# A change to a kernel

A Trainium2 kernel in raw Bass. Each change is traced through the code before it is run; then its result is given, and at the end why.

## The inputs

From the reference program:

~~~python
kernel_name = 'mk_gnn_ffn_d4_gnn_r16_c24d12'
~~~

The reference program's inputs, by name, type and shape:

~~~text
x: float32 [3125, 256]
src: int32 [53125]
dst: int32 [53125]
edge_attr_64: float32 [53125, 64]
edge_weight: float32 [53125]
L0_gnn_W: float32 [256, 256]
L0_gnn_b: float32 [256]
L0_gnn_a_src: float32 [1, 8, 32]
L0_gnn_a_trg: float32 [1, 8, 32]
L0_ffn_Wr: float32 [256, 8]
L0_ffn_br: float32 [8]
L0_ffn_W1: float32 [8, 256, 512]
L0_ffn_b1: float32 [8, 512]
L0_ffn_W2: float32 [8, 512, 256]
L0_ffn_b2: float32 [8, 256]
L0_ffn_gamma: float32 [256]
L0_ffn_beta: float32 [256]
L1_gnn_weight: float32 [256, 256]
L1_ffn_router_w1: float32 [256, 128]
L1_ffn_router_b1: float32 [128]
L1_ffn_router_w2: float32 [128, 6]
L1_ffn_router_b2: float32 [6]
L1_ffn_expert_w1: float32 [6, 256, 256]
L1_ffn_expert_b1: float32 [6, 256]
L1_ffn_expert_w2: float32 [6, 256, 256]
L1_ffn_expert_b2: float32 [6, 256]
L1_ffn_expert_w3: float32 [6, 256, 256]
L1_ffn_expert_b3: float32 [6, 256]
L2_gnn_W1: float32 [256, 256]
L2_gnn_b1: float32 [256]
L2_gnn_W2: float32 [256, 256]
L2_gnn_b2: float32 [256]
L2_gnn_W3: float32 [256, 256]
L2_gnn_b3: float32 [256]
L2_ffn_router_w: float32 [32, 256]
L2_ffn_router_b: float32 [32]
L2_ffn_W1: float32 [32, 256, 64]
L2_ffn_b1: float32 [32, 64]
L2_ffn_W2: float32 [32, 64, 256]
L2_ffn_b2: float32 [32, 256]
L3_gnn_W1: float32 [320, 256]
L3_gnn_b1: float32 [256]
L3_gnn_W2: float32 [256, 256]
L3_gnn_b2: float32 [256]
L3_gnn_Wg: float32 [320, 256]
L3_gnn_bg: float32 [256]
L3_gnn_gamma: float32 [256]
L3_gnn_beta: float32 [256]
L3_ffn_gamma: float32 [256]
L3_ffn_beta: float32 [256]
L3_ffn_Wr: float32 [256, 8]
L3_ffn_br: float32 [8]
L3_ffn_W1: float32 [8, 256, 512]
L3_ffn_b1: float32 [8, 512]
L3_ffn_W2: float32 [8, 512, 256]
L3_ffn_b2: float32 [8, 256]
~~~

## The kernel

This version passes the check below. Parts that the changes do not touch are left out, as marked.

~~~python
from contextlib import ExitStack
import concourse.bass as bass
from concourse import mybir
F32 = mybir.dt.float32
I32 = mybir.dt.int32
ALU = mybir.AluOpType
ACT = mybir.ActivationFunctionType
X = mybir.AxisListType.X
RMAX = bass.bass_isa.ReduceOp.max
P = 128
NT = 25
N = P * NT
REAL = 3125
LASTP = REAL - P * (NT - 1)
EC = 128
NCH = 416
ER = 4
D = 256
KD = D // 128
RING = 5
LOT = 8
# ... lines 22 to 30 left out
CW = N + 128
QUARTERS = ((0, 6), (6, 6), (12, 6), (18, 7))
CR = 8
CWID = 7 * P
ZC = CW // 8
# ... lines 36 to 39 left out
class Signal:
    def __init__(self, sem):
        self.sem = sem
        self.base = 0
    def at(self, n):
        return n + self.base
    def passed(self, n):
        self.base += n
class Signals:
    def __init__(self, sig):
        self.loaded = sig("loaded")
        self.chain = sig("chain")
        self.act_step = sig("act_step")
        self.pe_step = sig("pe_step")
        self.pool_step = sig("pool_step")
# ... lines 55 to 59 left out
        self.evicted = sig("evicted")
        self.xn_copied = sig("xn_copied")
        self.stored = sig("stored")
        self.used = sig("used")
        self.one_hot = sig("one_hot")
        self.agg_ready = sig("agg_ready")
# ... lines 66 to 70 left out
        self.y_ready = sig("y_ready")
        self.y_done = sig("y_done")
        self.pre_ready = sig("pre_ready")
        self.relu_done = sig("relu_done")
        self.gpre_done = sig("gpre_done")
        self.gate_done = sig("gate_done")
        self.core_ready = sig("core_ready")
        self.msg_done = sig("msg_done")
        self.edges_in = sig("edges_in")
        self.cleared = sig("cleared")
        self.runs_in = sig("runs_in")
        self.targets_stored = sig("targets_stored")
        self.sorted = sig("sorted")
        self.diagonal = sig("diagonal")
        self.var_ready = sig("var_ready")
# ... lines 86 to 91 stand in the diff
        self.steps = steps
        self.count = 0
    def mark(self, ins):
        self.count += 1
        ins.then_inc(self.steps.sem, 1)
    def wait(self):
        self.eng.wait_ge(self.steps.sem, self.steps.at(self.count))
class Carver:
    def __init__(self, flat):
        self.flat = flat
        self.used = 0
    def take(self, partitions, columns):
        self.used += columns
        return self.flat[0:partitions, self.used - columns:self.used]
def rounds(eng, count, body):
# ... lines 107 to 111 left out
def build_in(nc, io, out, ctx):
    def sb(name, shape, dt=F32, c=ctx):
        return c.enter_context(nc.sbuf_tensor(name, shape, dt))
    def sig(name):
        return Signal(ctx.enter_context(nc.semaphore(name)))
# ... lines 117 to 119 left out
    featT = sb("featT", [128, KD, N + EC])
    stage = sb("stage", [128, RING, 512])
    ident = sb("ident", [128, 128])
    iota = sb("iota", [EC, EC])
    ones = sb("ones", [128, 128])
    src_i = sb("src_i", [EC, NCH], I32)
    dloc = sb("dloc", [EC, NCH])
    ew = sb("ew", [EC, NCH])
    base_i = sb("base_i", [1, NCH // ER, ER], I32)
# ... lines 129 to 131 left out
    ps = ctx.enter_context(nc.psum_tensor("ps", [128, 8, 512], F32))
# ... lines 133 to 139 left out
    cell = sb("cell", [128, RUN], I32, early)
    times_seen = sb("times_seen", [128, RUN], F32, early)
    head = sb("head", [128, 1], F32, early)
# ... lines 143 to 149 left out
    reads = [0]
    def starts(eng, ns, m):
        reads[0] += 1
        regs = [eng.alloc_register(f"window{reads[0]}_{r}") for r in range(ER)]
        ns.load(regs, base_i[0:1, bass.ds(m, 1), :].rearrange("p a r -> p (a r)"))
        return [ns.snap(r, donate=True, min_val=0, max_val=N - 1) for r in regs]
    def dram(name, shape):
        return nc.dram_tensor(name, shape, F32).ap()
    t_att = dram("t_att", [N, AROW])
    t_tgt = dram("t_tgt", [N + EC, 2 * HEADS])
    t_row = dram("t_row", [N, D])
    t_dst = dram("t_dst", [128, RUN])
    t_cells = dram("t_cells", [N * CW + 128 * RUN, 1])
    t_count = t_cells[0:N * CW, :].rearrange("(s w) a -> s (w a)", w=CW)
# ... lines 164 to 183 left out
    def count_cells(dve):
        ch, c0 = g.sorted, sorted_by(len(merges))
# ... lines 186 to 188 left out
        dve.wait_ge(ch.sem, ch.at(c0))
        nc.vector.memset(again[:, 0:1], 0.0).then_inc(ch.sem, 1)
        nc.vector.memset(fresh[:, RUN - 1:RUN], 1.0).then_inc(ch.sem, 1)
        nc.vector.tensor_tensor(again[:, 1:RUN], found[:, 1:RUN], found[:, 0:RUN - 1], ALU.is_equal).then_inc(ch.sem, 1)
        nc.vector.tensor_tensor(fresh[:, 0:RUN - 1], found[:, 1:RUN], found[:, 0:RUN - 1], ALU.not_equal).then_inc(ch.sem, 1)
        dve.wait_ge(ch.sem, ch.at(c0 + 4))
        nc.vector.tensor_tensor_scan(times_seen[:], again, ones[:, 0:1].to_broadcast([128, RUN]), 0.0, ALU.mult, ALU.add).then_inc(ch.sem, 1)
        nc.vector.tensor_tensor(found, found, trash, ALU.subtract).then_inc(ch.sem, 1)
        dve.wait_ge(ch.sem, ch.at(c0 + 6))
        nc.vector.tensor_tensor(found, found, fresh, ALU.mult).then_inc(ch.sem, 1)
        dve.wait_ge(ch.sem, ch.at(c0 + 7))
        nc.vector.tensor_tensor(found, found, trash, ALU.add).then_inc(ch.sem, 1)
        dve.wait_ge(ch.sem, ch.at(c0 + 8))
# ... lines 202 to 214 left out
    def count_loops(dve, c0):
# ... lines 216 to 219 left out
        dve.wait_ge(ch.sem, ch.at(c0 + 1))
        nc.vector.tensor_scalar(near, number, 1.0 / (CW + 1), ROUND, ALU.mult, ALU.add).then_inc(ch.sem, 1)
        dve.wait_ge(ch.sem, ch.at(c0 + 2))
        nc.vector.tensor_scalar(near, near, ROUND, float(CW + 1), ALU.subtract, ALU.mult).then_inc(ch.sem, 1)
        dve.wait_ge(ch.sem, ch.at(c0 + 3))
        nc.vector.tensor_tensor(near, near, number, ALU.is_equal).then_inc(ch.sem, 1)
        dve.wait_ge(ch.sem, ch.at(c0 + 4))
        nc.vector.tensor_tensor(times_seen[:], times_seen[:], near, ALU.add).then_inc(ch.sem, 1)
    def write_loops(sp, first, tiles):
        with nc.allow_non_contiguous_dma(reason="one cell of each row"):
# ... lines 230 to 232 left out
        def _(pool):
            count_edges(pool, many)
    def normalize(tag, src, gamma=None, beta=None, to_xn=False, to_featT=False, table=None, scale=None, add_to_x=False, count=0):
        with ExitStack() as c:
            gb = sb(tag + "_gb", [P, 2, D], F32, c) if gamma is not None else None
            mean2, diff, m2, var, sd, rstd, mean = (small[:, k, :] for k in range(7))
            PRE = NT + 6
            PER = 2 if gamma is not None else 0
            LOT_STEPS = RING + 3
            with nc.Block() as block:
# ... lines 243 to 258 left out
                def _(dve):
# ... lines 260 to 272 left out
                    nc.vector.scalar_tensor_tensor(var, var, D / 4.0, m2, ALU.mult, ALU.add).then_inc(g.pool_step.sem, 1)
                    dve.wait_ge(g.pool_step.sem, g.pool_step.at(1))
                    nc.vector.tensor_scalar(var, var, 1.0 / D, EPS, ALU.mult, ALU.add).then_inc(ch.sem, 1)
                    dve.wait_ge(g.act_step.sem, g.act_step.at(1))
                    nc.vector.reciprocal(rstd, sd).then_inc(g.pool_step.sem, 1)
                    dve.wait_ge(g.pool_step.sem, g.pool_step.at(2))
                    if scale is not None:
                        nc.vector.tensor_tensor(rstd, rstd, scale[:], ALU.mult).then_inc(g.pool_step.sem, 1)
                        dve.wait_ge(g.pool_step.sem, g.pool_step.at(3))
# ... lines 282 to 304 left out
                    def add_lot(i, first):
                        c0 = PRE + LOT_STEPS * i
                        if not first:
                            dve.wait_ge(ch.sem, ch.at(c0))
# ... lines 309 to 313 left out
                        for q, op in ((0, ALU.mult), (1, ALU.add)):
                            dve.wait_ge(ch.sem, ch.at(c0 + RING + q))
                            nc.vector.tensor_tensor(lot, lot, gb[:, q:q + 1, :].to_broadcast([P, RING, D]), op).then_inc(ch.sem, 1)
                        dve.wait_ge(ch.sem, ch.at(c0 + RING + 2))
# ... lines 318 to 321 left out
                def _(act):
                    act.wait_ge(g.chain.sem, g.chain.at(PRE))
                    nc.scalar.activation(sd, var, ACT.Sqrt).then_inc(g.act_step.sem, 1)
                    def body(i, first):
                        for j in range(RING):
                            n = RING * i + j
                            if to_xn:
                                act.wait_ge(g.rows_ready.sem, g.rows_ready.at(n + 1))
                                nc.scalar.copy(xn[:, bass.ds(n, 1), :].rearrange("p a d -> p (a d)"), stage[0:P, j, 0:D]).then_inc(g.xn_copied.sem, 1)
                            if to_featT:
                                act.wait_ge(g.turned.sem, g.turned.at(n + 1))
                                nc.scalar.copy(featT[:, :, bass.ds(P * n, P)],
                                               ps[:, j, 0:KD * P].rearrange("p (k t) -> p k t", k=KD)).then_inc(g.evicted.sem, 1)
# ... lines 335 to 337 left out
                def _(pe):
                    def body(i, first):
                        for j in range(RING):
                            n = RING * i + j
                            pe.wait_ge(g.rows_ready.sem, g.rows_ready.at(n + 1))
                            if not first:
                                pe.wait_ge(g.evicted.sem, g.evicted.at(n - RING + 1))
# ... lines 345 to 382 left out
    def scales(dve, chain, i, done, offset=True, by=None):
# ... lines 384 to 411 left out
    def tiles(load, turn_weights, pe_ops, dve_ops, per, sp_rows=None, feat=featT, extra=False, count=0):
# ... lines 413 to 504 left out
    def begin(hst, own, shift, top, zeros, sums):
# ... lines 506 to 513 left out
        with ExitStack() as c:
# ... lines 515 to 521 left out
            part = sb("part", [128, 2], F32, c)
# ... lines 523 to 656 left out
                    act.dma_start(run_i[:, 1, :], io["dst_run"]).then_inc(g.runs_in.sem, 16)
# ... lines 658 to 744 left out
    def att_pass(own, hst, shift, top, sums, zeros):
        LOTS = AL
        with ExitStack() as c:
# ... lines 748 to 758 left out
            EB, AB, BANKS = 0, 2, 6
            t_flat = t_dst.rearrange("p r -> (p r)")
            with nc.Block() as block:
                @block.gpsimd
                def _(pool):
                    gathers(pool, t_att, rows, R, g.msg_done)
# ... lines 765 to 848 left out
                def _(act):
# ... lines 850 to 854 left out
                    def by_target(m, i, h, first):
# ... lines 856 to 861 left out
                        last.then_inc(g.evicted.sem, 1)
                        act.wait_ge(g.evicted.sem, g.evicted.at(m + 1))
                        nc.scalar.activation(lot, lot, ACT.Relu, bias=1.0, scale=-2.0).then_inc(g.turned.sem, 1)
                    def one_hots(m, i, h, first):
                        if not first:
                            act.wait_ge(g.agg_ready.sem, g.agg_ready.at(ER * (m - LOTS + 1)))
# ... lines 868 to 875 left out
                def _(pe):
# ... lines 877 to 884 left out
                    def products(m, i, h, first):
                        pe.wait_ge(g.one_hot.sem, g.one_hot.at(m + 1))
                        for j in range(ER):
# ... lines 888 to 894 left out
                            bank = AB + s % BANKS
                            for k in range(KD):
                                nc.tensor.matmul(ps[:, bank, k * EC:(k + 1) * EC], msg[:, s, k * 128:(k + 1) * 128], hot[:, s, :], start=True, stop=True)
                            nc.tensor.matmul(ps[0:EX, bank, KD * EC:KD * EC + EC], msg[:, s, D:D + EX], hot[:, s, :], start=True, stop=True).then_inc(g.agg_ready.sem, 1)
# ... lines 899 to 910 left out
    def edge_pass(tag, table, weight):
        with ExitStack() as c:
# ... lines 913 to 915 left out
            BANKS = 8
            with nc.Block() as block:
                @block.gpsimd
                def _(pool):
                    gathers(pool, table, rows, GR, g.agg_ready)
                @block.vector
                def _(dve):
                    nc.vector.memset(featT[:], 0.0).then_inc(g.added.sem, 1)
                    dve.wait_ge(g.added.sem, g.added.at(1))
                    def one_hots(m, i, h, first):
                        for j in range(ER):
                            nc.vector.tensor_scalar(hot[:, ER * h + j, :], iota[:], dloc[:, bass.ds(ER * m + j, 1)],
                                                    weight[:, bass.ds(ER * m + j, 1)], ALU.is_equal, ALU.mult).then_inc(g.one_hot.sem, 1)
                    def add(m, i, h, first):
                        for j, b in enumerate(starts(dve, nc.vector, m)):
                            n = ER * m + j
                            dve.wait_ge(g.agg_ready.sem, g.agg_ready.at(n + 1))
# ... lines 933 to 937 left out
                def _(pe):
                    def body(n, i, j, first):
# ... lines 940 to 946 left out
                        mm.then_inc(g.agg_ready.sem, 1)
# ... lines 948 to 964 left out
    def att_finish(sums, own, shift, top):
        with ExitStack() as c:
# ... lines 967 to 969 left out
            def use(dve, n, j, c0):
# ... lines 971 to 976 left out
                wait_chain(dve, c0 + 3)
                nc.vector.reciprocal(den[:, 1, :], den[:, 0, :]).then_inc(ch, 1)
                nc.vector.tensor_tensor(o[:, 1, :], o[:, 1, :], ps[0:P, j, 0:D], ALU.add).then_inc(ch, 1)
                wait_chain(dve, c0 + 5)
                nc.vector.tensor_tensor(o[:, 0, :].rearrange("p (h f) -> p f h", h=HEADS), by_head(o[:, 1, :]),
                                        den[:, 1, :].unsqueeze(1).to_broadcast([P, HF, HEADS]), ALU.mult).then_inc(ch, 1)
                wait_chain(dve, c0 + 6)
                nc.vector.tensor_tensor(tile_of(xres, n), tile_of(xres, n), o[:, 0, :], ALU.add).then_inc(ch, 1)
            flat = lambda t: t[:].rearrange("p t h -> p (t h)")
            with nc.Block() as block:
                @block.gpsimd
                def _(pool):
                    nc.gpsimd.partition_all_reduce(top[:, 1, 0:1], top[:, 0, 0:1], EC, RMAX).then_inc(g.pool_step.sem, 1)
                @block.vector
                def _(dve):
                    nc.vector.tensor_tensor(flat(own), flat(own), flat(shift), ALU.subtract).then_inc(g.chain.sem, 1)
                @block.scalar
                def _(act):
                    act.wait_ge(g.chain.sem, g.chain.at(1))
                    nc.scalar.activation(flat(own), flat(own), ACT.Exp)
                    act.wait_ge(g.pool_step.sem, g.pool_step.at(1))
                    nc.scalar.activation(flat(shift), flat(shift), ACT.Exp, bias=top[0:P, 1, 0:1], scale=-1.0).then_inc(g.act_step.sem, 1)
                @block.vector
                def _(dve):
                    dve.wait_ge(g.act_step.sem, g.act_step.at(1))
                    nc.vector.scalar_tensor_tensor(flat(shift), flat(shift), 1e-10, flat(own), ALU.mult, ALU.add)
# ... lines 1003 to 1006 left out
                def _(dve):
                    nc.vector.tensor_scalar(deg[:, 1, :], deg[:, 0, :], 1.0, None, ALU.add).then_inc(g.chain.sem, 1)
                    dve.wait_ge(g.act_step.sem, g.act_step.at(1))
                    nc.vector.reciprocal(dinv[:], deg[:, 0, :]).then_inc(g.chain.sem, 1)
                @block.scalar
                def _(act):
                    act.wait_ge(g.chain.sem, g.chain.at(1))
                    nc.scalar.activation(deg[:, 0, :], deg[:, 1, :], ACT.Sqrt).then_inc(g.act_step.sem, 1)
            g.chain.passed(2), g.act_step.passed(1)
    def finish_sums(rw1, rb1, rw2, rb2, rh, L, E, many):
        RH = 128
        AB, ABANKS, ZB, HB, LB = 0, 3, 3, 5, 7
        NL = 5
        AHEAD = 2 * RING
        with ExitStack() as c:
            w = sb("fs_w", [128, KD, D], F32, c)
            with nc.Block() as block:
                @block.gpsimd
                def _(pool):
                    count_edges(pool, many)
                @block.sync
                def _(sp):
                    sp.dma_start(w[:], halves(io["L1_gnn_weight"])).then_inc(g.loaded.sem, 16)
                    sp.dma_start(rw1[:], halves(io["L1_ffn_router_w1"])).then_inc(g.loaded.sem, 16)
                    sp.dma_start(rw2[:], io["L1_ffn_router_w2"]).then_inc(g.loaded.sem, 16)
                    sp.dma_start(rb2[:], io["L1_ffn_router_b2"].partition_broadcast(P)).then_inc(g.loaded.sem, 16)
                    with nc.allow_non_contiguous_dma(reason="128 numbers"):
                        sp.dma_start(rb1[:], io["L1_ffn_router_b1"].rearrange("(p a) -> p a", a=1)).then_inc(g.loaded.sem, 16)
                    store_rows(sp)
                @block.tensor
                def _(pe):
                    def weigh(t):
                        if t >= ABANKS:
                            pe.wait_ge(g.added.sem, g.added.at(t - ABANKS + 1))
                        for k in range(KD):
                            mm = nc.tensor.matmul(ps[:, AB + t % ABANKS, 0:D], featT[:, k, P * t:P * (t + 1)], w[:, k, :], start=(k == 0), stop=(k == KD - 1))
                        mm.then_inc(g.agg_ready.sem, 1)
                    def hidden(t):
                        pe.wait_ge(g.evicted.sem, g.evicted.at(t + 1))
                        if t >= 2:
                            pe.wait_ge(g.relu_done.sem, g.relu_done.at(t - 1))
                        for k in range(KD):
                            mm = nc.tensor.matmul(ps[:, HB + t % 2, 0:P], rw1[:, k, :], featT[:, k, P * t:P * (t + 1)], start=(k == 0), stop=(k == KD - 1))
                        mm.then_inc(g.hid_ready.sem, 1)
                    def logits(t):
                        pe.wait_ge(g.relu_done.sem, g.relu_done.at(t + 1))
# ... lines 1053 to 1066 left out
                def _(dve):
# ... lines 1068 to 1072 left out
                    for i in range(NLOT):
                        for t in lot_of(i):
                            dve.wait_ge(g.agg_ready.sem, g.agg_ready.at(t + 1))
# ... lines 1076 to 1085 left out
                def _(act):
                    def relu(t):
# ... lines 1088 to 1090 left out
                        nc.scalar.activation(rh[:, t % RING, :], ps[:, HB + t % 2, 0:P], ACT.Relu, bias=rb1[:]).then_inc(g.relu_done.sem, 1)
# ... lines 1092 to 1103 left out
        for s in (g.agg_ready, g.added, g.xn_copied, g.turned, g.evicted, g.hid_ready, g.relu_done, g.tile_ready):
            s.passed(NT)
        g.var_ready.passed(NLOT), g.sd_ready.passed(NLOT)
    def convolutions():
        LAYERS = 3
        NQ = len(QUARTERS)
        SP_LOT = 5
        LOADS = NT * NQ + NT // SP_LOT
        with ExitStack() as c:
            other = sb("cv_other", [P, NT, D], F32, c)
# ... lines 1114 to 1121 stand in the diff
                return feats[l % 2]
            def part(q, half):
                t0, nt = QUARTERS[q]
                wide = min(nt * P, REAL - t0 * P)
                cut = (0, (wide + 1) // 2, wide)
                return slice(cut[half], cut[half + 1])
            def bank(q, k, half):
                return 4 * (q % 2) + 2 * k + half
            def tile_bank(q, i):
# ... lines 1131 to 1146 stand in the diff
                            sp.wait_ge(g.used.sem, g.used.at(n - CR + 1))
                        sp.dma_start(dst, src).then_inc(wload[n % CR].sem, 16)
                    for l in range(LAYERS):
                        for q, (t0, nt) in enumerate(QUARTERS):
                            if q == 1:
# ... lines 1152 to 1164 stand in the diff
                        n = load_number(l, q, s)
                        pe.wait_ge(wload[n % CR].sem, wload[n % CR].at(16 * (n // CR + 1)))
                        if l > 0 and q == 0:
# ... lines 1168 to 1184 stand in the diff
                                for k in range(KD):
# ... lines 1186 to 1205 stand in the diff
                        pe.wait_ge(g.evicted.sem, g.evicted.at(4 * (NQ * l + q + 1)))
                        if i >= 4:
                            pe.wait_ge(g.chain.sem, g.chain.at(2 * (n - 4) + 1))
                        t = QUARTERS[q][0] + i
                        for k in range(KD):
                            mm = nc.tensor.matmul(ps[:, tile_bank(q, i), 0:D], featT[:, k, t * P:(t + 1) * P], w[:, l, k, :], start=(k == 0), stop=(k == KD - 1))
                        mm.then_inc(g.y_ready.sem, 1)
                    for l in range(LAYERS):
                        for q in range(NQ):
                            before = (l, q - 1) if q > 0 else (l - 1, NQ - 1)
                            begin = 14 if q == 1 else 8
                            for s in range(NT):
# ... lines 1218 to 1259 stand in the diff
                                if n >= 4:
                                    dve.wait_ge(g.chain.sem, g.chain.at(2 * (n - 4) + 2))
                                if i == 0 and q == 0:
                                    dve.wait_ge(g.loaded.sem, g.loaded.at(32 * (l + 1)))
                                nc.vector.scalar_tensor_tensor(h[:, n % 4, :], ps[:, tile_bank(q, i), 0:D], dinv[:, t:t + 1], b[:, l, :], ALU.mult, ALU.add).then_inc(g.chain.sem, 1)
                                dve.wait_ge(g.chain.sem, g.chain.at(2 * n + 1))
                                if l < LAYERS - 1:
                                    nc.vector.tensor_scalar(source(l + 1)[:, t, :], h[:, n % 4, :], 0.0, dinv[:, t:t + 1], ALU.max, ALU.mult).then_inc(g.chain.sem, 1)
                                else:
                                    nc.vector.tensor_tensor(xres[:, t, :], xres[:, t, :], h[:, n % 4, :], ALU.add).then_inc(g.chain.sem, 1)
# ... lines 1270 to 1277 stand in the diff
            y = sb("cp_y", [P, YR, RING, D], F32, c)
            w = sb("cp_w", [128, KD, 2 * D], F32, c)
            b = sb("cp_b", [P, 2 * D], F32, c)
            h = sb("cp_h", [P, RING, 2 * D], F32, c)
            ZB, HB, HBANKS = 0, 2, 6
            NL = 4
            with nc.Block() as block:
                @block.gpsimd
                def _(pool):
                    for t in range(NT):
                        nc.gpsimd.indirect_dma_start(out=y[:, t // RING, t % RING, :], out_offset=None, in_=t_slot,
                                                     in_offset=bass.IndirectOffsetOnAxis(ap=place[:, 0, t:t + 1], axis=0)).then_inc(gath[t // RING].sem, 16)
                @block.sync
                def _(sp):
                    sp.dma_start(w[:, :, 0:D], halves(io["L3_gnn_W1"][0:D, :])).then_inc(g.loaded.sem, 16)
                    sp.dma_start(w[:, :, D:2 * D], halves(io["L3_gnn_Wg"][0:D, :])).then_inc(g.loaded.sem, 16)
                    sp.dma_start(b[:, 0:D], io["L3_gnn_b1"].partition_broadcast(P)).then_inc(g.loaded.sem, 16)
                    sp.dma_start(b[:, D:2 * D], io["L3_gnn_bg"].partition_broadcast(P)).then_inc(g.loaded.sem, 16)
                    for t in range(NT):
                        sp.wait_ge(g.hid_done.sem, g.hid_done.at(t + 1))
                        sp.dma_start(t_edge[P * t:P * (t + 1), :], h[:, t % RING, :]).then_inc(store[t % RING].sem, 16)
                    for j in range(RING):
                        sp.wait_ge(store[j].sem, store[j].at(16 * NLOT))
                @block.tensor
                def _(pe):
                    def project(t):
                        pe.wait_ge(g.evicted.sem, g.evicted.at(t + 1))
                        if t >= HBANKS:
                            pe.wait_ge(g.hid_done.sem, g.hid_done.at(t - HBANKS + 1))
                        for k in range(KD):
                            mm = nc.tensor.matmul(ps[:, HB + t % HBANKS, :], featT[:, k, P * t:P * (t + 1)], w[:, k, :], start=(k == 0), stop=(k == KD - 1))
# ... lines 1309 to 1316 left out
                def _(dve):
# ... lines 1318 to 1323 left out
                    for i in range(NLOT):
                        dve.wait_ge(gath[i].sem, gath[i].at(16 * RING))
                        for j, t in enumerate(lot_of(i)):
                            nc.vector.scalar_tensor_tensor(xres[:, t, :], y[:, i % YR, j, :], 0.0, xres[:, t, :], ALU.max, ALU.add).then_inc(g.used.sem, 1)
                        dve.wait_ge(g.used.sem, g.used.at(RING * (i + 1)))
# ... lines 1329 to 1339 left out
                def _(act):
                    for i in range(NLOT):
                        deviation(act, i, i)
                        for t in lot_of(i):
                            row_of(act, t, lambda t: xres[:, t, :], i)
                            if t >= 1:
                                turned_row(act, t - 1, ZB)
                    turned_row(act, NT - 1, ZB)
        g.chain.passed(marked.pop()), g.loaded.passed(16 * NL), g.used.passed(NT), g.hid_done.passed(NT), g.hid_ready.passed(NT)
        g.xn_copied.passed(NT), g.turned.passed(NT), g.evicted.passed(NT), g.var_ready.passed(NLOT), g.sd_ready.passed(NLOT), g.scaled.passed(NLOT)
# ... lines 1350 to 1353 left out
    def edge_gated(gb, gcol, bcol, wr, br):
        DE = 64
        GE = 2 * ER
        with ExitStack() as c:
# ... lines 1358 to 1369 left out
            with nc.Block() as block:
                @block.gpsimd
                def _(pool):
                    def offset(n):
                        t = (n - 2 * GE) // GE
                        if n % GE or not 0 <= t < NT:
                            return
                        if t == 0:
                            pool.wait_ge(g.experts_in.sem, g.experts_in.at(16 * NF))
                        nc.gpsimd.tensor_tensor(xres[:, t, :], xres[:, t, :], gb[:, 1, :], ALU.add)
                    gathers(pool, t_edge, rows, GE, g.gpre_done, beside=offset)
# ... lines 1381 to 1403 left out
                def _(pe):
# ... lines 1405 to 1423 left out
                    def core(n, i, j, first):
                        pe.wait_ge(g.relu_done.sem, g.relu_done.at(n + 1))
                        for k in range(KD):
                            mm = nc.tensor.matmul(ps[:, j, 0:D], rT[:, j, k, :], w2[:, k, :], start=(k == 0), stop=(k == KD - 1))
                        mm.then_inc(g.core_ready.sem, 1)
                    def agg(n, i, j, first):
# ... lines 1430 to 1434 left out
                        mm.then_inc(g.agg_ready.sem, 1)
                    steps(pe, NCH, GE, [(1, core), (3, turn_pre), (0, agg), (4, attr_products)])
                @block.scalar
                def _(act):
                    def relu(n, i, j, first):
                        act.wait_ge(g.tile_ready.sem, g.tile_ready.at(n + 1))
                        if not first:
                            act.wait_ge(g.core_ready.sem, g.core_ready.at(n - GE + 1))
                        nc.scalar.activation(rT[:, j], ps[:, j, 0:KD * EC].rearrange("p (k t) -> p k t", k=KD), ACT.Relu).then_inc(g.relu_done.sem, 1)
                    def gate(n, i, j, first):
                        act.wait_ge(g.gpre_done.sem, g.gpre_done.at(n + 1))
                        nc.scalar.activation(pre[:, j, D:2 * D], pre[:, j, D:2 * D], ACT.Sigmoid).then_inc(g.gate_done.sem, 1)
                    def one_hots(n, i, j, first):
                        if not first:
                            act.wait_ge(g.agg_ready.sem, g.agg_ready.at(n - GE + 1))
# ... lines 1450 to 1457 left out
                def _(dve):
                    nc.vector.memset(featT[:, :, N:N + EC], 0.0).then_inc(g.added.sem, 1)
# ... lines 1460 to 1468 left out
                    def biased(n, i, j, first):
                        dve.wait_ge(g.core_ready.sem, g.core_ready.at(n + 1))
                        if not first:
                            dve.wait_ge(g.agg_ready.sem, g.agg_ready.at(n - GE + 1))
                        nc.vector.tensor_tensor(msg[:, j, :], ps[:, j, 0:D], b2[:], ALU.add).then_inc(g.msg_done.sem, 1)
                    def gated(n, i, j, first):
                        s = j
                        dve.wait_ge(g.msg_done.sem, g.msg_done.at(2 * n + 1))
                        dve.wait_ge(g.gate_done.sem, g.gate_done.at(n + 1))
                        nc.vector.tensor_tensor(msg[:, s, :], msg[:, s, :], pre[:, s, D:2 * D], ALU.mult).then_inc(g.msg_done.sem, 1)
                    def add(n, i, j, first):
# ... lines 1480 to 1482 left out
                        dve.wait_ge(g.agg_ready.sem, g.agg_ready.at(n + 1))
# ... lines 1484 to 1494 left out
    def finish_gated(gb, gcol, bcol, wr, br, L, E):
        with ExitStack() as c:
            part = sb("fg_part", [P, RING, D], F32, c)
            ZB, LB = 5, 7
            with nc.Block() as block:
                @block.sync
                def _(sp):
                    store_rows(sp)
                @block.tensor
                def _(pe):
# ... lines 1505 to 1510 left out
                    def logits(t):
                        pe.wait_ge(g.evicted.sem, g.evicted.at(t + 1))
# ... lines 1513 to 1523 left out
                    logits(NT - 1).then_inc(g.y_ready.sem, 1)
# ... lines 1525 to 1633 left out
            def _(act):
                for at, ap in marks:
                    act.wait_ge(ch.sem, ch.at(at))
                    nc.scalar.activation(ap, ap, ACT.Exp).then_inc(g.act_step.sem, 1)
# ... lines 1638 to 1644 left out
            def _(sp):
                sp.dma_start(w, halves(io["L2_ffn_router_w"])).then_inc(g.loaded.sem, 16)
                sp.dma_start(bias, io["L2_ffn_router_b"].partition_broadcast(P)).then_inc(g.loaded.sem, 16)
                store_rows(sp)
# ... lines 1649 to 1685 left out
            def _(act):
                deviation(act, 0, 0)
                for i in range(NLOT):
                    if i + 1 < NLOT:
                        deviation(act, i + 1, i + 1)
                    for t in lot_of(i):
                        turned_row(act, t, ZB)
# ... lines 1693 to 1788 left out
                def _(sp):
                    with nc.allow_non_contiguous_dma(reason="bias columns"):
                        for d, s in loads:
                            sp.dma_start(d, s).then_inc(g.experts_in.sem, 16)
                    for s in store:
                        sp.wait_ge(s.sem, s.at(16 * NLOT))
                @block.gpsimd
                def _(pool):
                    count_edges(pool, many)
# ... lines 1798 to 1882 left out
    def expert_tiles(E, TS, take_row, put_row, expert, leads, LD, hidden, last, every=0, affine=None, wake=0):
# ... lines 1884 to 1896 left out
        def tile_experts(eng, ns, l):
            known = []
            def of(n, j):
                if j == leads[l]:
                    reads[0] += 1
                    regs = [eng.alloc_register(f"expert{reads[0]}_{r}") for r in range(LOT)]
# ... lines 1903 to 1911 left out
        with nc.Block() as block:
# ... lines 1913 to 1936 left out
            def _(sp):
                def weights_in(l):
                    expert_of = tile_experts(sp, nc.sync, l)
                    def f(n, i, j, first):
                        e = expert_of(n, j)
                        if not (first and j < R):
                            sp.wait_ge(product[l].sem, product[l].at(n - R + 1))
                        sp.dma_start(w[l][:, j % R], hidden[l][1][bass.ds(e, 1)].rearrange("e (k p) f -> p (e k) f", p=128)).then_inc(wload[R * l + j % R].sem, 16)
                    return f
                steps(sp, TS, RI, [(leads[l], weights_in(l)) for l in range(NH)])
            @block.tensor
            def _(pe):
# ... lines 1949 to 1958 left out
                def multiply(l):
                    wide = hidden[l][0]
# ... lines 1961 to 1985 left out
            def _(act):
# ... lines 1987 to 1991 left out
                def rectify(l):
                    wide, column, func = hidden[l][0], hidden[l][2], hidden[l][3]
# ... lines 1994 to 2012 left out
            def _(dve):
# ... lines 2014 to 2021 left out
                def rectify(l):
                    wide, column = hidden[l][0], hidden[l][2]
# ... lines 2024 to 2052 left out
    def load_back(sp, y, picks, lots=range(NLOT)):
# ... lines 2054 to 2073 left out
            def _(sp):
                load_back(sp, y, 2)
                for i in range(NLOT):
                    sp.wait_ge(g.used.sem, g.used.at(2 * RING * (i + 1)))
                    sp.dma_start(result[i * RING * P:(i + 1) * RING * P, :].rearrange("(t p) d -> p t d", p=P), xres[:, RING * i:RING * (i + 1), :]).then_inc(g.loaded.sem, 16)
                sp.wait_ge(g.loaded.sem, g.loaded.at(16 * NLOT))
            @block.vector
            def _(dve):
                for i in range(NLOT):
                    add_back(dve, i, y, pw)
# ... lines 2084 to 2089 left out
                def _(pool):
                    count_edges(pool, RUN)
                @block.sync
                def _(sp):
                    load_back(sp, y, 2)
                @block.vector
                def _(dve):
                    chain = Chain(dve, g.chain)
                    for i in range(NLOT):
                        add_back(dve, i, y, pw)
                        dve.wait_ge(g.used.sem, g.used.at(2 * RING * (i + 1)))
                        moments(chain, i, lambda t: xres[:, t, :])
                        scales(dve, chain, i, i, by=dinv)
                    marked.append(chain.count)
                @block.scalar
                def _(act):
                    for i in range(NLOT):
                        deviation(act, i, i)
                        for t in lot_of(i):
                            row_of(act, t, lambda t: xres[:, t, :], i)
# ... lines 2110 to 2131 left out
                def _(sp):
                    sp.dma_start(wr[:], halves(io["L0_ffn_Wr"])).then_inc(g.loaded.sem, 16)
                    sp.dma_start(br[:], io["L0_ffn_br"].partition_broadcast(P)).then_inc(g.loaded.sem, 16)
                @block.vector
                def _(dve):
                    nc.vector.tensor_reduce(mean[:, :, P:P + 1], featT[:, :, 0:REAL], X, ALU.add).then_inc(g.chain.sem, 1)
                    wait_chain(dve, 1)
                    nc.vector.tensor_scalar(mean[:, :, P:P + 1], mean[:, :, P:P + 1], 1.0 / REAL, None, ALU.mult).then_inc(g.chain.sem, 1)
                    wait_chain(dve, 2)
                    nc.vector.tensor_copy(mean[:, :, 0:P], mean[:, :, P:P + 1].to_broadcast([128, KD, P])).then_inc(g.chain.sem, 1)
                    dve.wait_ge(g.turned.sem, g.turned.at(1))
                    nc.vector.tensor_tensor(L[:, 0, :], ps[0:P, 0, 0:E], br[:], ALU.add).then_inc(g.chain.sem, 1)
                @block.tensor
                def _(pe):
                    pe.wait_ge(g.loaded.sem, g.loaded.at(32))
                    pe.wait_ge(g.chain.sem, g.chain.at(3))
                    for k in range(KD):
                        mm = nc.tensor.matmul(ps[0:P, 0, 0:E], mean[:, k, 0:P], wr[:, k, :], start=(k == 0), stop=(k == KD - 1))
                    mm.then_inc(g.turned.sem, 1)
# ... lines 2151 to 2155 left out
                def _(sp):
                    for j in range(2):
                        r = nc.sync.value_load(pick[0:1, j:j + 1], min_val=0, max_val=E - 1)
                        sp.dma_start(w1[:, j], io["L0_ffn_W1"][bass.ds(r, 1)].rearrange("e (k p) f -> p (e k) f", p=128)).then_inc(wload[j].sem, 16)
                        sp.dma_start(w2[:, j], io["L0_ffn_W2"][bass.ds(r, 1)].rearrange("e (k p) f -> p (e k) f", p=128)).then_inc(wload[j].sem, 16)
                        sp.dma_start(b1rows[:, j, :], io["L0_ffn_b1"][bass.ds(r, 1)].rearrange("e (f p) -> (e f) p", p=128)).then_inc(wload[j].sem, 16)
                        sp.dma_start(b2[:, j, :], io["L0_ffn_b2"][bass.ds(r, 1)].rearrange("e d -> (e d)").partition_broadcast(P)).then_inc(wload[j].sem, 16)
                @block.tensor
                def _(pe):
                    for j in range(2):
                        pe.wait_ge(wload[j].sem, wload[j].at(64))
                        mm = nc.tensor.transpose(ps[:, 0, 4 * j:4 * j + 4], b1rows[:, j, :], ident[0:4, 0:4])
                    mm.then_inc(g.turned.sem, 1)
                @block.vector
                def _(dve):
                    dve.wait_ge(g.turned.sem, g.turned.at(1))
                    nc.vector.tensor_copy(b1[:].rearrange("p e f -> p (e f)"), ps[:, 0, 0:8])
                    nc.vector.tensor_scalar(bias[:], b2[:, 0, :], pw[:, 0, :], None, ALU.mult).then_inc(g.chain.sem, 1)
                    wait_chain(dve, 1)
                    nc.vector.scalar_tensor_tensor(bias[:], b2[:, 1, :], pw[:, 1, :], bias[:], ALU.mult, ALU.add)
                    for j in range(2):
                        nc.vector.tensor_scalar(w2[:, j], w2[:, j], pw[:, j, :], None, ALU.mult)
# ... lines 2178 to 2183 left out
    def ffn1():
        E, RH = 6, 128
        TS = 2 * NT + E - 1
        with ExitStack() as c:
# ... lines 2188 to 2209 left out
            column = lambda b: lambda e, k: b[:, bass.ds(e, 1), k]
# ... lines 2211 to 2309 left out
    arrays, io = {}, {}
# ... lines 2311 to 2324 left out
        io[name] = nc.dram_tensor("in_" + name, a.shape, _mybir.dt.from_np(a.dtype), kind="ExternalInput").ap()
# ... lines 2326 to 2333 left out
~~~

## The check

Each version is built for the chip and then run in the instruction-level simulator with its race detector on. The run must end, and the outputs must be finite and agree with the reference within bounds. A version can fail by a data race, a semaphore race, a deadlock, NaN or inf, wrong values, a read of memory that it has not written, or a refusal by the build. The simulator fills memory that was never written with NaN and refuses most reads of bytes that still belong to an earlier tile. The race detector takes semaphore waits and drains, with what follows from them, as order. Queue order serves between TensorE's matmuls and transposes, except in the row-tile case below; on another engine it does not order a compute instruction's write after an earlier compute instruction's read, whatever the distance. It also counts as data races, when nothing orders them, two engines on one PSUM bank and 32-partition quadrant, reads included; two matmuls from different row tiles of one tiling mode into one bank and quadrant; and two Pool instructions in which different Q7 cores both read or both write the same 16 partitions, the cores being counted from each operand's start partition. A wait on an engine's compute instruction covers its earlier compute instructions. Most reads of SBUF or PSUM bytes last written under another tensor's name are refused, padding included.

## Change 1, to the kernel above

~~~diff
--- before.py
+++ after.py
@@ -86,6 +86,10 @@
         self.sd_ready = sig("sd_ready")
         self.scaled = sig("scaled")
         self.experts_in = sig("experts_in")
+        self.heads_in = sig("heads_in")
+        self.table_clear = sig("table_clear")
+        self.head_added = sig("head_added")
+        self.shared_kept = sig("shared_kept")
 class Chain:
     def __init__(self, eng, steps):
         self.eng = eng
@@ -1114,8 +1118,8 @@
             cells = sb("cv_cells", [128, CR, CWID], F32, c)
             w = sb("cv_w", [128, LAYERS, KD, D], F32, c)
             b = sb("cv_b", [P, LAYERS, D], F32, c)
-            own_head = sb("cv_head", [128, N], F32, c)
-            shared = sb("cv_shared", [128, 2, D], F32, c)
+            heads = sb("cv_heads", [1, 128 // ER, ER], I32, c)
+            shared = sb("cv_shared", [128, KD, 128], F32, c)
             h = sb("cv_h", [P, 4, D], F32, c)
             feats = (xn, other)
             def source(l):
@@ -1131,16 +1135,29 @@
                 return 4 * (q % 2) + i % 4
             def tile_number(l, q, i):
                 return NT * l + QUARTERS[q][0] + i
-            def part_number(l, q, k, half):
-                return 4 * (NQ * l + q) + 2 * k + half
+            SHARED_AT = NT - 4
+            def head_columns(eng, ns, m):
+                reads[0] += 1
+                regs = [eng.alloc_register(f"head{reads[0]}_{r}") for r in range(ER)]
+                ns.load(regs, heads[0:1, bass.ds(m, 1), :].rearrange("p a r -> p (a r)"))
+                return [ns.snap(r, donate=True, min_val=0, max_val=REAL) for r in regs]
             def load_number(l, q, s):
-                return LOADS * l + NT * q + (NT // SP_LOT if q > 0 else 0) + s
+                if q == 0:
+                    return LOADS * l + s + (NT // SP_LOT if s >= SHARED_AT else 0)
+                return LOADS * l + NT * q + NT // SP_LOT + s
+            def shared_load_number(l, m):
+                return LOADS * l + SHARED_AT + m
             with nc.Block() as block:
                 @block.gpsimd
                 def _(pool):
-                    nc.gpsimd.iota(own_head[:], [[1, N]], base=0, channel_multiplier=0, allow_small_or_imprecise_dtypes=True).then_inc(g.pool_step.sem, 1)
+                    for l in range(LAYERS):
+                        if l > 0:
+                            pool.wait_ge(g.y_ready.sem, g.y_ready.at(NT * l))
+                        nc.gpsimd.memset(featT[:, :, 0:N], 0.0).then_inc(g.table_clear.sem, 1)
                 @block.sync
                 def _(sp):
+                    with nc.allow_non_contiguous_dma(reason="128 numbers"):
+                        sp.dma_start(heads[:].rearrange("a m r -> a (m r)"), io["dst_run"][:, 0:1].rearrange("p a -> a p")).then_inc(g.heads_in.sem, 16)
                     sp.wait_ge(counted.sem, counted.at(16 * RUN))
                     def load(n, dst, src):
                         if n >= CR:
@@ -1152,13 +1169,12 @@
                                 sp.dma_start(w[:, l], halves(io[f"L2_gnn_W{l + 1}"])).then_inc(g.loaded.sem, 16)
                                 sp.dma_start(b[:, l, :], io[f"L2_gnn_b{l + 1}"].partition_broadcast(P)).then_inc(g.loaded.sem, 16)
                             for s in range(NT):
+                                for m in range(NT // SP_LOT if q == 0 and s == SHARED_AT else 0):
+                                    n = shared_load_number(l, m)
+                                    load(n, cells[:, n % CR, 0:SP_LOT * 128].rearrange("p (s r) -> p s r", s=SP_LOT),
+                                         t_count[SP_LOT * m * P:SP_LOT * (m + 1) * P, N:CW].rearrange("(s p) r -> p s r", p=P))
                                 n = load_number(l, q, s)
                                 load(n, cells[:, n % CR, 0:nt * P], t_count[s * P:(s + 1) * P, t0 * P:(t0 + nt) * P])
-                            if q == 0:
-                                for m in range(NT // SP_LOT):
-                                    n = load_number(l, 0, NT + m)
-                                    load(n, cells[:, n % CR, 0:SP_LOT * 128].rearrange("p (s r) -> p s r", s=SP_LOT),
-                                         t_count[SP_LOT * m * P:SP_LOT * (m + 1) * P, N:CW].rearrange("(s p) r -> p s r", p=P))
                 @block.tensor
                 def _(pe):
                     def products(l, q, s):
@@ -1168,17 +1184,17 @@
                             pe.wait_ge(g.chain.sem, g.chain.at(2 * (NT * (l - 1) + s + 1)))
                         for k in range(KD):
                             for half in range(2):
-                                if q == 1 and s == 0 and bank(q, k, half) == 7:
-                                    pe.wait_ge(g.relu_done.sem, g.relu_done.at(2 * l + 2))
+                                if q == 1 and s == 0 and k == 0 and half == 0:
+                                    pe.wait_ge(g.shared_kept.sem, g.shared_kept.at(l + 1))
                                 at = part(q, half)
                                 mm = nc.tensor.matmul(ps[:, bank(q, k, half), 0:at.stop - at.start], source(l)[:, s, k * 128:(k + 1) * 128],
-                                                      cells[:, n % CR, at], start=(s == 0), stop=False)
+                                                      cells[:, n % CR, at], start=(s == 0), stop=(s == NT - 1))
                         mm.then_inc(g.used.sem, 1)
                     def shared_products(l):
                         if l > 0:
-                            pe.wait_ge(g.chain.sem, g.chain.at(2 * tile_number(l - 1, NQ - 1, QUARTERS[NQ - 1][1] - 1) + 1))
+                            pe.wait_ge(g.chain.sem, g.chain.at(2 * NT * l))
                         for m in range(NT // SP_LOT):
-                            n = load_number(l, 0, NT + m)
+                            n = shared_load_number(l, m)
                             pe.wait_ge(wload[n % CR].sem, wload[n % CR].at(16 * (n // CR + 1)))
                             for r in range(SP_LOT):
                                 s = SP_LOT * m + r
@@ -1186,20 +1202,6 @@
                                     mm = nc.tensor.matmul(ps[:, 4 + k, 0:128], source(l)[:, s, k * 128:(k + 1) * 128],
                                                           cells[:, n % CR, r * 128:(r + 1) * 128], start=(s == 0), stop=(s == NT - 1))
                             mm.then_inc(g.used.sem, 1)
-                    def shared_turned(l):
-                        pe.wait_ge(g.relu_done.sem, g.relu_done.at(2 * l + 1))
-                        for k in range(KD):
-                            mm = nc.tensor.transpose(ps[:, 7, k * 128:(k + 1) * 128], shared[:, 0, k * 128:(k + 1) * 128], ident[:])
-                        mm.then_inc(g.core_ready.sem, 1)
-                    def close(l, q):
-                        c0 = QUARTERS[q][0] * P
-                        if l == 0 and q == 0:
-                            pe.wait_ge(g.gate_done.sem, g.gate_done.at(2))
-                        for k in range(KD):
-                            for half in range(2):
-                                at = part(q, half)
-                                nc.tensor.matmul(ps[:, bank(q, k, half), 0:at.stop - at.start], shared[:, 1, k * 128:(k + 1) * 128],
-                                                 own_head[:, c0 + at.start:c0 + at.stop], start=False, stop=True).then_inc(g.agg_ready.sem, 1)
                     def weigh(l, q, i):
                         n = tile_number(l, q, i)
                         pe.wait_ge(g.loaded.sem, g.loaded.at(32 * (l + 1)))
@@ -1218,42 +1220,46 @@
                                 if s == 0 and (l, q) != (0, 0) and (l, q) != (0, 1):
                                     bl, bq = (l, q - 2) if q > 1 else (l - 1, NQ + q - 2)
                                     pe.wait_ge(g.chain.sem, g.chain.at(2 * tile_number(bl, bq, QUARTERS[bq][1] - 1) + 1))
+                                if q == 0 and s == SHARED_AT:
+                                    shared_products(l)
                                 products(l, q, s)
-                                if q == 1 and s == 5:
-                                    close(l, 0)
                                 i = s - begin
                                 if before[0] >= 0 and 0 <= i < QUARTERS[before[1]][1]:
                                     weigh(before[0], before[1], i)
-                            if q == 0:
-                                shared_products(l)
-                                shared_turned(l)
-                            else:
-                                close(l, q)
                     for i in range(QUARTERS[NQ - 1][1]):
                         weigh(LAYERS - 1, NQ - 1, i)
                 @block.scalar
                 def _(act):
+                    for l in range(LAYERS):
+                        act.wait_ge(g.used.sem, g.used.at(shared_load_number(l, NT // SP_LOT - 1) + 1))
+                        if l > 0:
+                            act.wait_ge(g.head_added.sem, g.head_added.at(128 * l))
+                        nc.scalar.copy(shared[:], ps[:, 4:6, 0:128]).then_inc(g.shared_kept.sem, 1)
+                @block.vector
+                def _(dve):
+                    def add_heads(l):
+                        dve.wait_ge(g.table_clear.sem, g.table_clear.at(l + 1))
+                        dve.wait_ge(g.shared_kept.sem, g.shared_kept.at(l + 1))
+                        for m in range(128 // ER):
+                            for r, column in enumerate(head_columns(dve, nc.vector, m)):
+                                p = ER * m + r
+                                dve.wait_ge(g.head_added.sem, g.head_added.at(128 * l + p))
+                                at = featT[:, :, bass.ds(column, 1)]
+                                nc.vector.tensor_tensor(at, at, shared[:, :, p:p + 1], ALU.add).then_inc(g.head_added.sem, 1)
+                        dve.wait_ge(g.head_added.sem, g.head_added.at(128 * (l + 1)))
                     def keep(l, q):
                         c0 = QUARTERS[q][0] * P
+                        dve.wait_ge(g.used.sem, g.used.at(load_number(l, q, NT - 1) + 1))
                         for k in range(KD):
                             for half in range(2):
                                 at = part(q, half)
-                                act.wait_ge(g.agg_ready.sem, g.agg_ready.at(part_number(l, q, k, half) + 1))
-                                nc.scalar.copy(featT[:, k, c0 + at.start:c0 + at.stop], ps[:, bank(q, k, half), 0:at.stop - at.start]).then_inc(g.evicted.sem, 1)
+                                wide = featT[:, k, c0 + at.start:c0 + at.stop]
+                                nc.vector.tensor_tensor(wide, wide, ps[:, bank(q, k, half), 0:at.stop - at.start], ALU.add).then_inc(g.evicted.sem, 1)
+                    dve.wait_ge(g.heads_in.sem, g.heads_in.at(16))
                     for l in range(LAYERS):
-                        act.wait_ge(g.used.sem, g.used.at(load_number(l, 0, NT + NT // SP_LOT - 1) + 1))
-                        nc.scalar.copy(shared[:, 0, :].rearrange("p (k r) -> p k r", k=KD), ps[:, 4:6, 0:128]).then_inc(g.relu_done.sem, 1)
-                        act.wait_ge(g.core_ready.sem, g.core_ready.at(l + 1))
-                        nc.scalar.copy(shared[:, 1, :].rearrange("p (k f) -> p k f", k=KD), ps[:, 7, 0:KD * 128].rearrange("p (k f) -> p k f", k=KD)).then_inc(g.relu_done.sem, 1)
-                        for q in range(NQ):
+                        add_heads(l)
+                        for q, (t0, nt) in enumerate(QUARTERS):
                             keep(l, q)
-                @block.vector
-                def _(dve):
-                    nc.vector.memset(featT[:, :, REAL:N], 0.0).then_inc(g.gate_done.sem, 1)
-                    dve.wait_ge(g.pool_step.sem, g.pool_step.at(1))
-                    nc.vector.tensor_scalar(own_head[:], own_head[:], head[:], None, ALU.is_equal).then_inc(g.gate_done.sem, 1)
-                    for l in range(LAYERS):
-                        for q, (t0, nt) in enumerate(QUARTERS):
                             for i in range(nt):
                                 n, t = tile_number(l, q, i), t0 + i
                                 dve.wait_ge(g.y_ready.sem, g.y_ready.at(n + 1))
@@ -1270,8 +1276,8 @@
         for n, sem in enumerate(wload):
             sem.passed(16 * ((LOADS * LAYERS - n + CR - 1) // CR))
         g.used.passed(LOADS * LAYERS), g.loaded.passed(32 * LAYERS)
-        g.pool_step.passed(1), g.gate_done.passed(2), g.core_ready.passed(LAYERS), g.relu_done.passed(2 * LAYERS)
-        g.agg_ready.passed(4 * NQ * LAYERS), g.evicted.passed(4 * NQ * LAYERS)
+        g.heads_in.passed(16), g.table_clear.passed(LAYERS), g.shared_kept.passed(LAYERS), g.head_added.passed(128 * LAYERS)
+        g.evicted.passed(4 * NQ * LAYERS)
         g.y_ready.passed(NT * LAYERS), g.chain.passed(2 * NT * LAYERS)
     def collect_and_project(place):
         with ExitStack() as c:
~~~

### Trace

Step 1, the hunks in order.
- Signals gains four semaphores: heads_in, table_clear, head_added and shared_kept.
- own_head [128, 3200] goes, heads [1, 32, 4] int32 arrives, and shared becomes [128, KD, 128].
- load_number is renumbered around SHARED_AT = 21, with shared_load_number and head_columns added.
- Pool clears featT[:, :, 0:N] per layer in place of the iota.
- SP loads heads and moves the five shared loads before s = 21 of q = 0.
- PE loses shared_turned and close. Its products stop at s = 24, and shared_products moves to s = 21 (banks 4, 5).
- ACT only copies shared. DVE takes add_heads and keep.
- The passed() totals change.

Step 2, load numbers. LOADS = 25*4 + 5 = 105. At l=0, q=0, s = 0..20 give 0..20, the shared loads give 21..25, and s = 21..24 give 26..29. For q=1, s=0 gives 25+5 = 30, and q=3, s=24 gives 75+5+24 = 104. Layer 1 starts at 105. SP issues in exactly this order, because the inner m loop runs before load s = 21. PE runs shared_products(l) before products(l, 0, 21), so `used` rises in the same order. Load 21 goes to slot 5 after used >= 14, which covers load 13 in that slot. PE waits for wload[5] at 16*(21//8+1) = 48. A slot's next DMA starts only after its consumer passed the wait, so no two DMAs share a semaphore in flight. The numbering holds.

Step 3, heads. SP writes 128 int32 values into one partition with a [1, 128] source of stride RUN, under the permission for noncontiguous DMA. DVE waits `g.heads_in.at(16)` before any register load; the Trainium skill's DMA page makes the full 16 the sign that all data landed. Nothing else writes heads, so it is written before its first read.

Step 4, is the arithmetic the same? The old close computed, for column t, the sum over r of shared[r, f]*(t == head[r]). The new form adds shared[f, k, p] to featT[f, k, heads[p]]. The matmul into `ps[:, 4 + k, 0:128]` has source features as stationary operand and cells as moving operand, so its partitions are f and its columns are r. ACT's [128, 2, 128] copy needs no transpose. The operands at and shared[:, :, p:p+1] are both [128, KD, 1]. Repeated heads accumulate because each add waits for `head_added` at 128*l + p.

One point depends on left-out lines: that head equals column 0 of dst_run. The load of dst_run into run_i[:, 1, :] fits that, but the line computing head is not shown. A padding head of 3125 would now be added to column 3125, where the old part() stopped at REAL. That puts a finite value in a pad row. How pad rows' cells are counted is left out.

Step 5, featT's clearing. For l=0 Pool clears at block entry. For l=1 it waits y_ready >= 25, the last weigh of layer 0; that PE instruction followed the evicted wait, so both DVE's writes and PE's reads of layer 0 precede the clear. DVE waits table_clear l+1 before its first add. Columns REAL..N, once cleared by DVE, now come from the same memset. Weigh waits `evicted`, which DVE posts after table_clear, so PE also sees the zeros. Ordered throughout.

Step 6, DVE against itself. The 128 adds form a chain, and a last wait at 128*(l+1) precedes keep. Keep reads featT and one PSUM operand in fp32, which is legal, with disjoint output parts. The tile loop does not read featT. At the next layer, add_heads follows keep through evicted, PE, y_ready and Pool. The skill's warning that a DRAIN does not protect a same-engine read-after-write is met by these semaphores.

Step 7, shared. ACT waits used >= 105*l + 26, the last shared load's product. Its overwrite at l=1 waits head_added >= 128, which is every DVE read of the earlier contents. DVE reads after shared_kept l+1. Closed on both sides.

Step 8, PSUM banks 4 and 5. At l=0 they are free until q=1, whose first product waits shared_kept >= 1 at k=0, half=0, thus before any of banks 4..7. At l=1, q=0, weigh(0, 3, i) runs at s = 8..14 into 4 + i%4. Before s = 21, shared_products waits chain >= 50. The last tile's second increment is 50, so DVE has read all those banks and written all 25 source tiles, which shared_products also reads in full. ACT copies banks 4 and 5 while PE writes banks 0..3. DVE meanwhile is in add_heads or in keep(l, 0) on banks 0..3, and that keep waits used >= 105*l + 30. No two engines meet in a bank.

Step 9, the other banks. keep(l, 1) reads banks 4..7 after used reaches load 54 + 1, while q=2 products write 0..3 after the chain wait for quarter 0's last tile. weigh(l, 1, 0) overwrites bank 4 only after evicted >= 8. For i >= 4, weigh waits for the DVE read of tile n-4. Quarter 3 to the next layer's quarter 0 alternates the same way. Removing close also removes its early partial stop, and `stop=(s == NT - 1)` now ends each group. start at s=0 clears one bank per group, and each group has its own bank.

Step 10, can moving keep to DVE make a cycle? DVE finishes quarter q's tiles before keep(q+1). PE issues weigh(q) inside quarter q+1 at s = 8..14 (14..19 for q=0) and needs only keep(q), done earlier. At l=1 the chain >= 50 wait needs only weighs issued by s = 14. Pool's clear needs y_ready 25, also issued by then. add_heads(1) needs shared_kept 2, which ACT posts from shared_products. Biases and weights arrive when SP enters q=1, before s = 14 weighs. No cycle.

Step 11, registers. head_columns runs 32*3 = 96 times in unrolled Python with four registers each, 384 names on DVE. The names are distinct by reads[0], and `donate=True` is the form starts uses. Whether the builder recycles registers after last use is not on the page, and the Trainium skill does not say. This stays an open risk of a build refusal.

Step 12, totals. heads_in 16, table_clear 3, shared_kept 3, head_added 384 and evicted 48 match what is posted. pool_step, gate_done, core_ready, relu_done and agg_ready lose both their posts and their passed(). Space shrinks by about 12 KiB per partition.

Step 13, weighing. No fault was found on the printed lines. The riskiest new access is the register-addressed add into featT, closed by `dve.wait_ge(g.table_clear.sem, g.table_clear.at(l + 1))` and the head_added chain. What remains is the register count and the unseen definition of head. The forecast is a pass, with a build refusal the likeliest alternative.

Verdict before the run: it passes the check (chance of passing: 78 in 100).

### Result

The version passed the check. It also gave the right result on a Trainium2 chip.

## Why change 1 passed

A near version failed with a data race:

~~~text
RaceCondition: Single-core race (core 0)
READ(cv_other) without proper synchronization with prior op WRITE(cv_other) which is DVE instruction #3563, but this READ is only synchronized with DVE instructions through #3562.
Prior Instruction I-35114 : DVE TensorScalarPtr wait:S[chain]>=1079 out=[dt.float32@cv_other_set+6144:[[6400, 128], [1, 256]]] in=[dt.float32@cv_h_set:[[1024, 128], [1, 256]], 0, dt.float32@dinv_set+24:[[25, 128], [1, 1]]] op0=AluOpType.max reverse0=False op1=AluOpType.mult reverse1=False apply_transpose=False is_tensor_scalar_addr=False is_scalar_tensor_tensor=False is_tensor_tensor_scan=False negate_second_output=False  update:S[chain]++1
[cut]
~~~

From that version to this one:

~~~diff
--- before.py
+++ after.py
@@ -1193,5 +1193,5 @@
                     def shared_products(l):
                         if l > 0:
-                            pe.wait_ge(g.chain.sem, g.chain.at(2 * tile_number(l - 1, NQ - 1, QUARTERS[NQ - 1][1] - 1) + 1))
+                            pe.wait_ge(g.chain.sem, g.chain.at(2 * NT * l))
                         for m in range(NT // SP_LOT):
                             n = shared_load_number(l, m)
~~~

It was most likely to break at the moved call. `shared_products(l)` now runs at `s == SHARED_AT`, which is 21, before `products(l, 0, 21)` to `products(l, 0, 24)`, yet its inner loop reads all 25 tiles of `source(l)`.

DVE posts `chain` twice per tile: first for `h`, then for the write into `source(l + 1)`. The near version waited for `2 * tile_number(...) + 1`, which is 2*24 + 1 = 49 at l = 1, only the last tile's `h`. This version waits for `2 * NT * l` = 50, its second post.

The message shows exactly that gap. The unordered write goes to `cv_other_set+6144`, and 6144/256 is tile 24. It is the instruction that itself waits for `S[chain]>=1079`, the post of its own tile's `h`, and the reader is ordered only through DVE #3562, one short of #3563. The reading instruction is cut off; it is likely the `shared_products` matmul of tile 24.

In the kernel before the change the same 49 stood, but the call came after s = 24. There `pe.wait_ge(g.chain.sem, g.chain.at(2 * (NT * (l - 1) + s + 1)))` in `products` had already waited for 50 on the same engine.

The deciding rule is in the check above and the message: a wait on an engine's compute instruction covers that instruction and its earlier compute instructions, never the next. The chip run of this version gave the right result; no chip run of the near version is shown.

The trace in hindsight. No step that the verdict rests on is false, but three details are. Step 9 speaks of an early partial stop in `close`, whose `stop=True` matmuls came last in each group and covered the same columns as the products. Step 10 says that `weigh` needs only `keep(q)`; it also waits for `loaded` and, for `i >= 4`, for the `chain` post of tile n-4, as step 9 says, and neither closes a cycle. Step 12's saving is 13 KiB per partition, not about 12: 12800 bytes of `own_head` and 1024 of `shared` go, and 512 of `heads` come. Step 8 decided it: `shared_products` waits for 50, the last tile's second increment, so all 25 source tiles are written before PE reads them. That is the very count the near version lacked.

Step 11 left the 384 register names open, and step 4 rested on the left-out definition of `head` and on the unseen cells of pad rows. The pass settles all three for this build and these inputs.

To carry over. When a read of a whole buffer is moved ahead of a loop whose waits used to cover it, recount its own wait. Where a producer posts one semaphore twice per tile, check that the count names the post of the write being read.
